# Attention front end: RoPE combine and k split moved from GpSimd to VectorE, fewer marker increments in the VectorE norm chains, shorter score-to-exp lag

A Trainium2 kernel in raw Bass, reviewed for correctness before it was run.

## The reference

~~~python
import numpy as np
import jax
import jax.numpy as jnp
def _softmax(x, axis=-1):
    return jax.nn.softmax(x, axis=axis)
def _gelu(x):
    return jax.nn.gelu(x, approximate=True)
def _silu(x):
    return jax.nn.silu(x)
def _sigmoid(x):
    return jax.nn.sigmoid(x)
def _layernorm(x, axis=-1, eps=1e-05):
    m = jnp.mean(x, axis=axis, keepdims=True)
    v = jnp.var(x, axis=axis, keepdims=True)
    return (x - m) / jnp.sqrt(v + eps)
def _scatter_add(tgt, idx, src, axis=0):
    return tgt.at[idx].add(src)
def _segment_sum(src, seg, n):
    return jax.ops.segment_sum(src, seg, n)
kernel_name = 'mk_seq_postln_d1_jaxref_r4_3487b8'
def setup_inputs(seed: int=0):
    np.random.seed(seed)
    _w = jnp.asarray
    def _L0_attn_setup():
        import jax, jax.numpy as jnp
        import numpy as np
        N_HEAD = 16
        LATENT = 32
        def _rotate_half(x):
            xe = x[..., ::2]
            xo = x[..., 1::2]
            return jnp.stack((-xo, xe), axis=-1).reshape(x.shape)
        def _rope_tables(T, latent_dim, dtype):
            inv_freq = 1.0 / 10000.0 ** (jnp.arange(0, latent_dim, 2, dtype=jnp.float32) / latent_dim)
            t = jnp.arange(T, dtype=jnp.float32)
            freqs = jnp.outer(t, inv_freq)
            cos = jnp.repeat(jnp.cos(freqs), 2, axis=-1)[:, :latent_dim]
            sin = jnp.repeat(jnp.sin(freqs), 2, axis=-1)[:, :latent_dim]
            return (cos.astype(dtype), sin.astype(dtype))
        key = jax.random.key(seed)
        ks = jax.random.split(key, 14)
        C = 256
        hd = C // N_HEAD
        L = LATENT
        s = 0.02
        return {'x': jax.random.normal(ks[0], (4, 512, C), jnp.float32), 'c_attn_w': jax.random.normal(ks[1], (3 * C, C), jnp.float32) * s, 'c_attn_b': jnp.zeros((3 * C,), jnp.float32), 'q2l_w': jax.random.normal(ks[2], (L, hd), jnp.float32) * s, 'q2l_b': jnp.zeros((L,), jnp.float32), 'kv2l_w': jax.random.normal(ks[3], (L, hd), jnp.float32) * s, 'kv2l_b': jnp.zeros((L,), jnp.float32), 'l2o_w': jax.random.normal(ks[4], (hd, L), jnp.float32) * s, 'l2o_b': jnp.zeros((hd,), jnp.float32), 'wqk_w': jax.random.normal(ks[5], (L, L), jnp.float32) * s, 'wqk_b': jnp.zeros((L,), jnp.float32), 'cproj_w': jax.random.normal(ks[6], (C, C), jnp.float32) * s, 'cproj_b': jnp.zeros((C,), jnp.float32)}
    _L0_attn_in = _L0_attn_setup()
    def _L0_ffn_setup():
        import jax, jax.numpy as jnp
        import numpy as np
        B, N, D = (4, 1024, 256)
        E, S, F = (16, 64, 512)
        DO = 256
        EPS = 1e-05
        def _layernorm(x, g, b):
            mu = jnp.mean(x, axis=-1, keepdims=True)
            var = jnp.mean(jnp.square(x - mu), axis=-1, keepdims=True)
            return (x - mu) * jax.lax.rsqrt(var + EPS) * g + b
        key = jax.random.key(seed)
        ks = jax.random.split(key, 8)
        d = {'x': jax.random.normal(ks[0], (B, N, D), dtype=jnp.float32), 'norm_g': jnp.ones((D,), jnp.float32), 'norm_b': jnp.zeros((D,), jnp.float32), 'slot_g': jnp.ones((D,), jnp.float32), 'slot_b': jnp.zeros((D,), jnp.float32), 'scale': jnp.ones((1,), jnp.float32), 'slot_embeds': jax.random.normal(ks[1], (E, S, D), jnp.float32) / np.sqrt(D), 'Wg': jax.random.normal(ks[2], (E, D, F), jnp.float32) * np.sqrt(2.0 / (D + F)), 'bg': jnp.zeros((E, F), jnp.float32), 'Wu': jax.random.normal(ks[3], (E, D, F), jnp.float32) * np.sqrt(2.0 / (D + F)), 'bu': jnp.zeros((E, F), jnp.float32), 'Wd': jax.random.normal(ks[4], (E, F, DO), jnp.float32) * np.sqrt(2.0 / (F + DO)), 'bd': jnp.zeros((E, DO), jnp.float32)}
        return d
    _L0_ffn_in = _L0_ffn_setup()
    _d = {'L0_attn_x': _L0_attn_in['x'], 'L0_attn_c_attn_w': _L0_attn_in['c_attn_w'], 'L0_attn_c_attn_b': _L0_attn_in['c_attn_b'], 'L0_attn_q2l_w': _L0_attn_in['q2l_w'], 'L0_attn_q2l_b': _L0_attn_in['q2l_b'], 'L0_attn_kv2l_w': _L0_attn_in['kv2l_w'], 'L0_attn_kv2l_b': _L0_attn_in['kv2l_b'], 'L0_attn_l2o_w': _L0_attn_in['l2o_w'], 'L0_attn_l2o_b': _L0_attn_in['l2o_b'], 'L0_attn_wqk_w': _L0_attn_in['wqk_w'], 'L0_attn_wqk_b': _L0_attn_in['wqk_b'], 'L0_attn_cproj_w': _L0_attn_in['cproj_w'], 'L0_attn_cproj_b': _L0_attn_in['cproj_b'], 'L0_ffn_norm_g': _L0_ffn_in['norm_g'], 'L0_ffn_norm_b': _L0_ffn_in['norm_b'], 'L0_ffn_slot_g': _L0_ffn_in['slot_g'], 'L0_ffn_slot_b': _L0_ffn_in['slot_b'], 'L0_ffn_scale': _L0_ffn_in['scale'], 'L0_ffn_slot_embeds': _L0_ffn_in['slot_embeds'], 'L0_ffn_Wg': _L0_ffn_in['Wg'], 'L0_ffn_bg': _L0_ffn_in['bg'], 'L0_ffn_Wu': _L0_ffn_in['Wu'], 'L0_ffn_bu': _L0_ffn_in['bu'], 'L0_ffn_Wd': _L0_ffn_in['Wd'], 'L0_ffn_bd': _L0_ffn_in['bd']}
    _x0 = _d['L0_attn_x']
    _d['L0_attn_x'] = jax.random.normal(jax.random.fold_in(jax.random.key(seed), 1), (8, 512, 256), dtype=_x0.dtype)
    del _x0
    return _d
def reference(L0_attn_x, L0_attn_c_attn_w, L0_attn_c_attn_b, L0_attn_q2l_w, L0_attn_q2l_b, L0_attn_kv2l_w, L0_attn_kv2l_b, L0_attn_l2o_w, L0_attn_l2o_b, L0_attn_wqk_w, L0_attn_wqk_b, L0_attn_cproj_w, L0_attn_cproj_b, L0_ffn_norm_g, L0_ffn_norm_b, L0_ffn_slot_g, L0_ffn_slot_b, L0_ffn_scale, L0_ffn_slot_embeds, L0_ffn_Wg, L0_ffn_bg, L0_ffn_Wu, L0_ffn_bu, L0_ffn_Wd, L0_ffn_bd):
    def _L0_attn_ref(x, c_attn_w, c_attn_b, q2l_w, q2l_b, kv2l_w, kv2l_b, l2o_w, l2o_b, wqk_w, wqk_b, cproj_w, cproj_b):
        import jax, jax.numpy as jnp
        import numpy as np
        N_HEAD = 16
        LATENT = 32
        def _rotate_half(x):
            xe = x[..., ::2]
            xo = x[..., 1::2]
            return jnp.stack((-xo, xe), axis=-1).reshape(x.shape)
        def _rope_tables(T, latent_dim, dtype):
            inv_freq = 1.0 / 10000.0 ** (jnp.arange(0, latent_dim, 2, dtype=jnp.float32) / latent_dim)
            t = jnp.arange(T, dtype=jnp.float32)
            freqs = jnp.outer(t, inv_freq)
            cos = jnp.repeat(jnp.cos(freqs), 2, axis=-1)[:, :latent_dim]
            sin = jnp.repeat(jnp.sin(freqs), 2, axis=-1)[:, :latent_dim]
            return (cos.astype(dtype), sin.astype(dtype))
        B, T, C = x.shape
        H = N_HEAD
        hd = C // H
        L = q2l_w.shape[0]
        qkv = x @ c_attn_w.T + c_attn_b
        q, k, v = jnp.split(qkv, 3, axis=2)
        def heads(t):
            return t.reshape(B, T, H, hd).transpose(0, 2, 1, 3)
        q, k, v = (heads(q), heads(k), heads(v))
        q_lat = q @ q2l_w.T + q2l_b
        k_lat = k @ kv2l_w.T + kv2l_b
        v_lat = v @ kv2l_w.T + kv2l_b
        cos, sin = _rope_tables(T, L, x.dtype)
        cos = cos[None, None]
        sin = sin[None, None]
        q_lat = q_lat * cos + _rotate_half(q_lat) * sin
        k_lat = k_lat * cos + _rotate_half(k_lat) * sin
        q_for_k = q_lat @ wqk_w.T + wqk_b
        att = jnp.einsum('bhql,bhkl->bhqk', q_for_k, k_lat) * L ** (-0.5)
        causal = jnp.tril(jnp.ones((T, T), dtype=bool))
        att = jnp.where(causal[None, None], att, -jnp.inf)
        att = jax.nn.softmax(att, axis=-1)
        y_lat = jnp.einsum('bhqk,bhkl->bhql', att, v_lat)
        y = y_lat @ l2o_w.T + l2o_b
        y = y.transpose(0, 2, 1, 3).reshape(B, T, C)
        return y @ cproj_w.T + cproj_b
    def _L0_ffn_ref(x, norm_g, norm_b, slot_g, slot_b, scale, slot_embeds, Wg, bg, Wu, bu, Wd, bd):
        import jax, jax.numpy as jnp
        import numpy as np
        B, N, D = (4, 1024, 256)
        E, S, F = (16, 64, 512)
        DO = 256
        EPS = 1e-05
        def _layernorm(x, g, b):
            mu = jnp.mean(x, axis=-1, keepdims=True)
            var = jnp.mean(jnp.square(x - mu), axis=-1, keepdims=True)
            return (x - mu) * jax.lax.rsqrt(var + EPS) * g + b
        x = _layernorm(x, norm_g, norm_b)
        se = _layernorm(slot_embeds, slot_g, slot_b) * scale
        logits = jnp.einsum('bnd,esd->bnes', x, se)
        dispatch = jax.nn.softmax(logits, axis=1)
        combine = jax.nn.softmax(logits.reshape(x.shape[0], x.shape[1], -1), axis=-1)
        slots = jnp.einsum('bnd,bnes->besd', x, dispatch)
        gate = jax.nn.gelu(jnp.einsum('besd,edf->besf', slots, Wg) + bg[None, :, None, :], approximate=False)
        up = jnp.einsum('besd,edf->besf', slots, Wu) + bu[None, :, None, :]
        eout = jnp.einsum('besf,efo->beso', gate * up, Wd) + bd[None, :, None, :]
        eout = eout.reshape(eout.shape[0], -1, eout.shape[-1])
        return jnp.einsum('bns,bso->bno', combine, eout)
    x = L0_attn_x
    x = _layernorm(x + _L0_attn_ref(x, L0_attn_c_attn_w, L0_attn_c_attn_b, L0_attn_q2l_w, L0_attn_q2l_b, L0_attn_kv2l_w, L0_attn_kv2l_b, L0_attn_l2o_w, L0_attn_l2o_b, L0_attn_wqk_w, L0_attn_wqk_b, L0_attn_cproj_w, L0_attn_cproj_b), axis=-1)
    x = _layernorm(x + _L0_ffn_ref(x, L0_ffn_norm_g, L0_ffn_norm_b, L0_ffn_slot_g, L0_ffn_slot_b, L0_ffn_scale, L0_ffn_slot_embeds, L0_ffn_Wg, L0_ffn_bg, L0_ffn_Wu, L0_ffn_bu, L0_ffn_Wd, L0_ffn_bd), axis=-1)
    return x
_drawn_inputs = setup_inputs
def setup_inputs(seed=0):
    import zlib
    import numpy as np
    out = dict(_drawn_inputs(seed))
    spreads = {'L0_attn_c_attn_b': (0.0, 0.8),
     'L0_attn_q2l_b': (0.0, 0.8),
     'L0_attn_kv2l_b': (0.0, 0.8),
     'L0_attn_l2o_b': (0.0, 0.1),
     'L0_attn_wqk_b': (0.0, 0.8),
     'L0_attn_cproj_b': (0.0, 0.1),
     'L0_ffn_norm_g': (1.0, 0.2),
     'L0_ffn_norm_b': (0.0, 0.1),
     'L0_ffn_slot_g': (1.0, 0.2),
     'L0_ffn_slot_b': (0.0, 0.1),
     'L0_ffn_bg': (0.0, 0.1),
     'L0_ffn_bu': (0.0, 0.1),
     'L0_ffn_bd': (0.0, 0.1)}
    factors = {'L0_attn_c_attn_w': 8.0,
     'L0_attn_q2l_w': 8.0,
     'L0_attn_kv2l_w': 8.0,
     'L0_attn_l2o_w': 8.0,
     'L0_attn_wqk_w': 8.0}
    for name, (base, spread) in spreads.items():
        noise = np.random.default_rng([zlib.crc32(name.encode()), seed]).standard_normal(out[name].shape)
        drawn = base * np.exp(spread * noise) if base else spread * noise
        out[name] = jnp.asarray(drawn.astype(out[name].dtype))
    for name, factor in factors.items():
        out[name] = (out[name] * factor).astype(out[name].dtype)
    return out
~~~

## The kernel before

This version passed the check below.

Parts that the change does not touch are left out, as marked.

~~~python
import concourse.bass as bass
from concourse import mybir
B, T, C = 8, 512, 256
H, HD, L = 16, 16, 32
E, S, F, DO = 16, 64, 512, 256
P = 128
GH = P // L
G = H // GH
NT = T // P
NC = C // P
NS = E * S // P
NF = F // P
NP = E // 2
TERMS = 3
KS_ROWS = TERMS * L
EPS = 1e-5
SCALE = float(L) ** -0.5
MASKED = -1e30
RSQRT_MAGIC = 1597463007.0
NEWTON = 3
RING = 3
ST_LAG = 13
def batch_schedule():
    steps = [("xT",), ("qk", 0), ("qk", 1), ("v",), ("latent", 0), ("latent", 1), ("wqk", 0), ("wqk", 1)]
    units = 2 * NT * G
    for u in range(units + ST_LAG + 6):
        if u in (2, 10):
            steps.append(("latent", u // 8 + 2))
        if u in (7, 15):
            steps.append(("wqk", u // 8 + 2))
        if u < units:
            steps.append(("max", u // 8, u % 8 // 2, u % 2))
        if u >= 9 and (u - 9) % 8 == 0 and (u - 9) // 8 < G:
            steps.append(("negmax", (u - 9) // 8))
        v = u - ST_LAG
        if 0 <= v < units:
            steps.append(("exp", v // 8, v % 8 // 2, v % 2))
        w = v - 2
        if w >= 0 and w % 2 == 1 and w < units:
            steps.append(("pv", w // 8, w % 8 // 2))
            if w % 8 == 7:
                steps.append(("y", w // 8))
        if v - 5 >= 0 and (v - 5) % 8 == 7 and (v - 5) // 8 < G:
# ... lines 44 to 50 left out
PAIR_STEPS = ("xT", "qk", "v", "latent", "max", "exp", "cproj", "zT", "s1", "s2", "d", "c2", "slots")
MISC_STEPS = ("wqk", "negmax", "ynorm")
def block_kernel(nc, a, out):
    f32, f32r, bf16, i32 = mybir.dt.float32, mybir.dt.float32r, mybir.dt.bfloat16, mybir.dt.int32
    ALU, ACT, AX = mybir.AluOpType, mybir.ActivationFunctionType, mybir.AxisListType
# ... lines 56 to 58 left out
    PAIRS = len(pair_no)
    FILLS = [len(range(r, PAIRS, RING)) for r in range(RING)]
    x1_dram = nc.dram_tensor("x1_dram", (B, P, NT * C), f32).ap()
    c2_dram = nc.dram_tensor("c2_dram", (B, P, NS * T), f32).ap()
    sl_dram = nc.dram_tensor("sl_dram", (E, P, NC, B, S), f32).ap()
    KB = 1024
# ... lines 65 to 185 left out
    ring = [nc.alloc_psum_tensor(f"ring{r}", [P, 2, 512], f32) for r in range(RING)]
    misc = nc.alloc_psum_tensor("misc", [P, 512], f32)
    ybank = nc.alloc_psum_tensor("ybank", [P, 512], f32)
# ... lines 189 to 225 left out
    out_ready, out_stored = sem("out_ready"), sem("out_stored")
    def slot(step):
        return pair_no[step] % RING
    def fill_count(b, step, done=1):
        return b * FILLS[slot(step)] + pair_no[step] // RING + done
    def misc_count(b, step, done=1):
# ... lines 232 to 234 left out
    GBD_DVE, BIAS_DVE, SE_NORM_DVE, SE_DVE, SETUP_DVE = 1, 3, 26, 29, 32
    SETUP_ACT, SETUP_PE = NC, 5
    SETUP_LOADS = 16 * (13 + 3 * (P // HD) + 3 * GH)
    SETUP_LOADS2 = 16 * (2 * (P // HD) + GH + H + 1)
    BATCH_CHAIN, COMBINE_CHAIN = 42, 26
    HIGHS = 1 + 2 * NC + 2 * (NS // 2)
# ... lines 241 to 243 left out
    EXPERT_FILLS = len(expert_steps) // RING
# ... lines 245 to 251 left out
    def mm3(dst, lh, ll, rh, rl, first, last):
        nc.tensor.matmul(dst, lh, rh, start=first, stop=False)
        nc.tensor.matmul(dst, ll, rh, start=False, stop=False)
        return nc.tensor.matmul(dst, lh, rl, start=False, stop=last)
    def fp(ap):
        return ap.bitcast(f32)
    def apart(engine):
        engine.sem_inc(waited, 1)
    def repeat(engine, round_, n):
# ... lines 261 to 263 left out
    with nc.Block() as block:
        @block.sync
        def _(sp):
# ... lines 267 to 301 left out
            def batch(b):
                sp.wait_ge(drained[slot(("slots", 1))], b * FILLS[slot(("slots", 1))])
                apart(sp)
                for i in range(2):
# ... lines 306 to 311 left out
                for st in steps:
                    if st[0] == "wqk":
                        g, src = st[1], stg[st[1] % 2]
                        sp.wait_ge(misc_drained, misc_count(b, st))
                        apart(sp)
                        sp.wait_ge(k_low, b * G + g + 1)
                        apart(sp)
                        for h in range(GH):
# ... lines 320 to 324 left out
                            )):
                                dst, part = qks[n * L:(n + 1) * L, g, h, :, :], src[rows, w, :]
                                sp.dma_start(fp(dst), fp(part)).then_inc(stacked[g], 16)
                    elif st[0] == "negmax":
                        g = st[1]
                        sp.wait_ge(misc_drained, misc_count(b, st))
                        apart(sp)
                        for h in range(GH):
                            sp.dma_start(fp(qks[KS_ROWS:KS_ROWS + 2, g, h, 0, :]),
                                         fp(mts[g % 2][2 * h:2 * h + 2, :])).then_inc(max_placed[g], 16)
                    elif st[0] == "cproj":
                        sp.wait_ge(x1_ready, b + 1)
                        apart(sp)
                        sp.dma_start(x1_dram[b, :, :], x1[:, :, :]).then_inc(x1_stored, 16)
                    elif st[0] == "c2":
                        n = st[1]
                        sp.wait_ge(drained[slot(st)], fill_count(b, st))
                        apart(sp)
                        sp.dma_start(c2_dram[b, :, 2 * n * T:2 * (n + 1) * T], c2s[n % 2][:, :, :]).then_inc(c2_stored[n % 2], 16)
                    elif st[0] == "slots":
                        n = st[1]
                        sp.wait_ge(drained[slot(st)], fill_count(b, st))
                        apart(sp)
                        for d in range(NC):
# ... lines 349 to 387 left out
            def combine(q, i, more):
                b = 2 * q + i
                if more:
# ... lines 391 to 397 left out
                    else:
                        sp.wait_ge(out_ready, 2 * q)
                        apart(sp)
                    load_batch(b + 1, 1 - i)
                sp.wait_ge(out_ready, b + 1)
                apart(sp)
                sp.dma_start(out[b, :, :].rearrange("(n p) c -> p n c", p=P), y3[i][:, :, :]).then_inc(out_stored, 16)
            load_batch(0, 0)
# ... lines 406 to 411 left out
            sp.wait_ge(out_stored, B * 16)
        @block.gpsimd
        def _(pool):
            nc.gpsimd.memset(wl[:, :, :], 0.0).then_inc(pool_ready, 1)
            nc.gpsimd.memset(wq[:, :], 0.0).then_inc(pool_ready, 1)
            nc.gpsimd.memset(cw[:, :, :], 0.0).then_inc(pool_ready, 1)
            nc.gpsimd.memset(ident[:, :], 0.0).then_inc(pool_ready, 1)
            nc.gpsimd.memset(identb[:, :], 0.0).then_inc(pool_ready, 1)
            nc.gpsimd.memset(maskb[:, :], 0.0).then_inc(pool_ready, 1)
            nc.gpsimd.memset(pick[:, :], 0.0).then_inc(pool_ready, 1)
            nc.gpsimd.memset(ones[:, :], 1.0).then_inc(pool_ready, 1)
            nc.gpsimd.memset(va[:, :, :, :], 1.0).then_inc(pool_ready, 1)
            nc.gpsimd.memset(ones2[:, :], 1.0).then_inc(pool_ready, 1)
            pool.wait_ge(pool_ready, 10)
            for m in (ident, identb):
                nc.gpsimd.affine_select(out=m[:, :], in_=m[:, :], compare_op=ALU.not_equal, fill=1.0, base=0,
                                        pattern=[[-1, P]], channel_multiplier=1).then_inc(pool_ready, 1)
            nc.gpsimd.affine_select(out=maskb[:, :], in_=maskb[:, :], compare_op=ALU.is_ge, fill=MASKED, base=0,
                                    pattern=[[-1, P]], channel_multiplier=1).then_inc(pool_ready, 1)
            nc.gpsimd.affine_select(out=pick[:, :], in_=pick[:, :], compare_op=ALU.not_equal, fill=1.0, base=-HD,
                                    pattern=[[-L, GH], [0, L]], channel_multiplier=1).then_inc(pool_ready, 1)
            pool.wait_ge(setup_dve, GBD_DVE)
            g3 = gbd[:, :].rearrange("p (h o) -> p h o", o=HD)
            nc.gpsimd.affine_select(out=g3, in_=g3, compare_op=ALU.is_ge, fill=0.0, base=0,
                                    pattern=[[-HD, P // HD], [0, HD]], channel_multiplier=1).then_inc(pool_ready, 1)
            pool.wait_ge(pool_ready, 15)
            nc.gpsimd.affine_select(out=g3, in_=g3, compare_op=ALU.is_ge, fill=0.0, base=HD - 1,
                                    pattern=[[HD, P // HD], [0, HD]], channel_multiplier=-1).then_inc(pool_ready, 1)
            def batch(b):
                last_use = fill_count(b, ("cproj",)) - FILLS[slot(("cproj",))]
                pool.wait_ge(drained[slot(("cproj",))], max(last_use, 0) if isinstance(b, int) else last_use)
                pool.dma_start(x[:, :, :], a["x"][b, :, :].rearrange("(n p) c -> p n c", p=P)).then_inc(x_loaded, 16)
                for st in steps:
                    if st[0] == "wqk":
                        g = st[1]
                        pool.wait_ge(shuffled, b * G + g + 1)
                        nc.gpsimd.tensor_tensor(out=rot[:, :, :], in0=rot[:, :, :], in1=sin2, op=ALU.mult).then_inc(sined, 1)
                        pool.wait_ge(sined, b * G + g + 1)
                        pool.wait_ge(drained[slot(("latent", g))], fill_count(b, ("latent", g)))
                        nc.gpsimd.tensor_tensor(out=rope[:, :, :], in0=rope[:, :, :], in1=rot[:, :, :], op=ALU.add).then_inc(roped, 1)
                        pool.wait_ge(k_high, b * G + g + 1)
                        nc.gpsimd.tensor_tensor(out=stg[g % 2][:, 3, :], in0=rope[:, 1, :], in1=fp(stg[g % 2][:, 2, :]),
                                                op=ALU.subtract).then_inc(k_low, 1)
                    elif st[0] == "exp" and st[3] == 1:
                        g, j = st[1:3]
                        pool.wait_ge(drained[slot(("exp", g, j, 0))], fill_count(b, ("exp", g, j, 0)))
                        pool.wait_ge(drained[slot(st)], fill_count(b, st))
                        apart(pool)
                        m = pt[j % 2][:, :, 0:P]
                        nc.gpsimd.affine_select(out=m, in_=m, compare_op=ALU.is_ge, fill=0.0, base=0,
                                                pattern=[[0, GH], [1, P]], channel_multiplier=-1).then_inc(masked, 1)
                    elif st[0] == "zT":
                        pool.wait_ge(z_high, b + 1)
                        nc.gpsimd.tensor_tensor(out=zl[:, :, :], in0=z[:, :, :], in1=fp(zh[:, :, :]), op=ALU.subtract).then_inc(z_low, 1)
                    elif st[0] == "c1norm":
                        n = st[1]
                        pool.wait_ge(cs_recip, b * NT + n + 1)
                        apart(pool)
                        nc.gpsimd.tensor_scalar(out=c1[:, n, :], in0=c1[:, n, :], scalar1=RCS[:, n:n + 1], scalar2=None,
                                                op0=ALU.mult).then_inc(c1_ready, 1)
            repeat(pool, batch, B)
            def split_low(p, i):
                n = 2 * p + i
                pool.wait_ge(w_high, n * 4 + 3)
                pool.wait_ge(w_loaded[i], (p + 1) * 80)
                nc.gpsimd.tensor_tensor(out=wul[i][:, :, :], in0=wu[i][:, :, :], in1=fp(wuh[i][:, :, :]), op=ALU.subtract).then_inc(w_low_pool, 1)
            def expert(p, i, more):
                if more:
                    split_low(p + i, 1 - i)
                for f in range(NF):
                    n = (2 * p + i) * NF + f
                    pool.wait_ge(hid_high, n + 1)
                    nc.gpsimd.tensor_tensor(out=hl[:, f, :], in0=hid[f % 2][:, :], in1=fp(hh[:, f, :]), op=ALU.subtract).then_inc(hid_low, 1)
            split_low(0, 0)
            def pair(p):
                for i in range(2):
                    expert(p, i, True)
            repeat(pool, pair, NP - 1)
            expert(NP - 1, 0, True)
            expert(NP - 1, 1, False)
            def combine_two(q):
                for i in range(2):
                    b = 2 * q + i
                    pool.wait_ge(eo_high, b + 1)
                    nc.gpsimd.tensor_tensor(out=eol[i][:, :, :], in0=eo[:, :, b, :], in1=fp(eoh[i][:, :, :]), op=ALU.subtract).then_inc(eo_low, 1)
            repeat(pool, combine_two, B // 2)
        @block.scalar
        def _(act):
# ... lines 500 to 502 left out
            def batch(b):
                for st in steps:
# ... lines 505 to 507 left out
                    if st[0] == "xT":
                        act.wait_ge(full, fill_count(b, st))
                        nc.scalar.activation(xth[:, :, :], tile[:, :, :], ACT.Copy).then_inc(high, 1)
                    elif st[0] == "qk":
                        act.wait_ge(full, fill_count(b, st))
                        for m in range(NC):
                            n = NC * st[1] + m
                            nc.scalar.activation(qth[:, n, :], tile[:, m, :], ACT.Identity, bias=bqk[:, n:n + 1]).then_inc(high, 1)
                    elif st[0] == "latent":
                        g = st[1]
                        act.wait_ge(full, fill_count(b, st))
                        act.wait_ge(shuffled, b * G + g)
                        if g == 0:
# ... lines 521 to 523 left out
                    elif st[0] == "wqk":
                        g = st[1]
                        s = stg[g % 2]
                        act.wait_ge(stacked[(g + 2) % G], (b + (g >= 2)) * 3 * GH * 16)
                        act.wait_ge(roped, b * G + g + 1)
                        nc.scalar.activation(s[:, 2, :], rope[:, 1, :], ACT.Copy).then_inc(k_high, 1)
                        act.wait_ge(misc_filled, misc_count(b, st))
                        nc.scalar.activation(s[:, 1, :], misc[:, :], ACT.Identity, bias=bwq[:, 0:1]).then_inc(q_high, 1)
# ... lines 532 to 536 left out
                    elif st[0] == "exp":
                        g, j, hp = st[1:]
                        n = T - j * P
                        act.wait_ge(full, fill_count(b, st))
                        nc.scalar.activation(pt[j % 2][:, 2 * hp:2 * hp + 2, 0:n], tile[:, :, 0:n], ACT.Exp, scale=SCALE).then_inc(empty, 1)
                    elif st[0] == "y":
# ... lines 543 to 546 left out
                    elif st[0] == "zT":
                        act.wait_ge(z_ready, b + 1)
                        nc.scalar.activation(zh[:, :, :], z[:, :, :], ACT.Copy).then_inc(z_high, 1)
                        act.wait_ge(empty, fill_count(b, st))
                        nc.scalar.activation(xnh[:, :, :], xn[:, :, :], ACT.Copy).then_inc(xn_high, 1)
                    elif st[0] == "s1":
# ... lines 553 to 564 left out
                    elif st[0] == "d":
                        n = st[1]
                        act.wait_ge(full, fill_count(b, st))
                        dst = dh[:, :, n % 2 * 256:n % 2 * 256 + 256].rearrange("p n (k s) -> p k n s", k=2)
                        for k in range(2):
                            nc.scalar.activation(dst[:, k], tile[:, k, :].rearrange("p (n s) -> p n s", n=NT), ACT.Copy).then_inc(high, 1)
                    elif st[0] == "c2":
                        n = st[1]
                        act.wait_ge(full, fill_count(b, st))
                        act.wait_ge(c2_stored[n % 2], (b * 2 + n // 2) * 16)
                        nc.scalar.activation(c2s[n % 2][:, :, :], tile[:, :, :], ACT.Copy).then_inc(empty, 1)
                    elif st[0] == "slots":
                        n = st[1]
                        act.wait_ge(full, fill_count(b, st))
                        act.wait_ge(sl_stored, (b * 2 + n) * NC * 16)
                        for d in range(NC):
# ... lines 581 to 640 left out
        def _(dve):
# ... lines 642 to 660 left out
            for c in range(NC):
                link(nc.vector.tensor_copy(w3h[:, c, 0:2 * C], w3[:, c, 0:2 * C]))
                link(nc.vector.tensor_tensor(out=w3l[:, c, 0:2 * C], in0=w3[:, c, 0:2 * C], in1=fp(w3h[:, c, 0:2 * C]), op=ALU.subtract))
            dve.wait_ge(loaded2, SETUP_LOADS2)
            link(nc.vector.tensor_copy(wlh[:, :, :], wl[:, :, :]))
            link(nc.vector.tensor_tensor(out=wll[:, :, :], in0=wl[:, :, :], in1=fp(wlh[:, :, :]), op=ALU.subtract))
            dve.wait_ge(setup_pe, 2)
            link(nc.vector.tensor_copy(w3h[:, :, 2 * C:3 * C], ring[0][:, :, 0:C]))
            link(nc.vector.tensor_tensor(out=w3l[:, :, 2 * C:3 * C], in0=ring[0][:, :, 0:C], in1=fp(w3h[:, :, 2 * C:3 * C]), op=ALU.subtract))
            dve.wait_ge(setup_pe, 3)
            link(nc.vector.tensor_copy(bv[:, :], ring[1][:, 0, 0:C]))
# ... lines 672 to 678 left out
            for n in range(NS):
                last = nc.vector.tensor_scalar(out=se[:, n, :], in0=se[:, n, :], scalar1=meanvar[:, n, 0:1], scalar2=ny[:, n:n + 1],
                                               op0=ALU.subtract, op1=ALU.mult)
            link(last)
            assert count[0] == SE_NORM_DVE
            link(nc.vector.tensor_scalar(out=sg[:, :], in0=sg[:, :], scalar1=ss[:, 0:1], scalar2=None, op0=ALU.mult))
            link(nc.vector.tensor_scalar(out=sb_[:, :], in0=sb_[:, :], scalar1=ss[:, 0:1], scalar2=None, op0=ALU.mult))
            for c in range(NC):
                dve.wait_ge(setup_pe, 4 + c)
                src = (ring[2], ring[0])[c]
                link(nc.vector.tensor_scalar(out=seT[:, c, :].rearrange("p (k s) -> p k s", k=2), in0=src[:, :, :],
                                             scalar1=sg[:, c:c + 1], scalar2=sb_[:, c:c + 1], op0=ALU.mult, op1=ALU.add))
                assert count[0] == SE_DVE + c
            for c in range(NC):
                dve.wait_ge(setup_act, c + 1)
                link(nc.vector.tensor_tensor(out=sel_[:, c, :], in0=seT[:, c, :], in1=fp(seh[:, c, :]), op=ALU.subtract))
            assert count[0] == SETUP_DVE, count[0]
            def batch(b):
                chain = [0]
                def blink(ins):
                    chain[0] += 1
                    ins.then_inc(dve_chain, 1)
                    dve.wait_ge(dve_chain, b * BATCH_CHAIN + chain[0])
                    apart(dve)
                def norm(src, dst, nmean, n):
                    for k in range(n):
                        last = nc.vector.bn_stats(stats[:, k, :], src[:, k, :])
                    blink(last)
                    for k in range(n):
                        last = nc.vector.bn_aggr(meanvar[:, k, :], stats[:, k, :])
                    blink(last)
                    rsqrt(blink, meanvar[:, 0:n, 1], nv[:, 0:n], ny[:, 0:n], nt_[:, 0:n])
                    for k in range(n):
                        last = nc.vector.tensor_scalar(out=dst[:, k, :], in0=src[:, k, :], scalar1=meanvar[:, k, 0:1],
                                                       scalar2=ny[:, k:k + 1], op0=ALU.subtract, op1=ALU.mult)
                    return last
                for st in steps:
                    if st[0] in PAIR_STEPS:
                        tile = ring[slot(st)]
                        full, empty = filled[slot(st)], drained[slot(st)]
                    if st[0] == "xT":
                        dve.wait_ge(high, b * HIGHS + 1)
                        nc.vector.tensor_tensor(out=xtl[:, :, :], in0=tile[:, :, :], in1=fp(xth[:, :, :]), op=ALU.subtract).then_inc(empty, 1)
                    elif st[0] == "qk":
                        dve.wait_ge(high, b * HIGHS + 1 + NC * (st[1] + 1))
                        for m in range(NC):
                            n = NC * st[1] + m
                            last = nc.vector.scalar_tensor_tensor(out=qtl[:, n, :], in0=tile[:, m, :], scalar=bqk[:, n:n + 1],
                                                                  in1=fp(qth[:, n, :]), op0=ALU.add, op1=ALU.subtract)
                        last.then_inc(empty, 1)
                    elif st[0] == "v":
                        dve.wait_ge(full, fill_count(b, st))
                        for k in range(2):
                            last = nc.vector.tensor_tensor(
                                out=va[:, 2 * k:2 * k + 2, :, 0:HD],
                                in0=tile[:, k, :].rearrange("p (t h o) -> p t h o", t=2, o=HD),
                                in1=bcast(bv[:, :].rearrange("p (h o) -> p h o", o=HD).unsqueeze(1), [P, 2, H, HD]), op=ALU.add)
                        last.then_inc(empty, 1)
                    elif st[0] == "latent":
                        g = st[1]
                        dve.wait_ge(lat_biased, (b * G + g + 1) * 2)
                        dve.wait_ge(roped, b * G + g)
                        apart(dve)
                        nc.vector.stream_shuffle(rot[:, :, :], lat[:, :, :], [i ^ 1 for i in range(L)]).then_inc(shuffled, 1)
                        dve.wait_ge(k_low, b * G + g)
                        if g:
                            dve.wait_ge(misc_filled, misc_count(b, ("wqk", g - 1)))
                        for w in range(2):
                            last = nc.vector.scalar_tensor_tensor(out=rope[:, w, :], in0=tile[:, w, :], scalar=blat[:, w:w + 1],
                                                                  in1=cos[:, :], op0=ALU.add, op1=ALU.mult)
                        last.then_inc(empty, 1)
                    elif st[0] == "wqk":
                        g = st[1]
                        dve.wait_ge(q_high, b * G + g + 1)
                        nc.vector.scalar_tensor_tensor(out=stg[g % 2][:, 0, :], in0=misc[:, :], scalar=bwq[:, 0:1],
                                                       in1=fp(stg[g % 2][:, 1, :]), op0=ALU.add, op1=ALU.subtract).then_inc(misc_drained, 1)
                    elif st[0] == "max":
                        g, i, hp = st[1:]
                        dve.wait_ge(full, fill_count(b, st))
                        nc.vector.tensor_reduce(out=mx[:, g, i, 2 * hp:2 * hp + 2], in_=tile[:, :, 0:(i + 1) * P], axis=AX.X,
                                                op=ALU.max).then_inc(empty, 1)
                    elif st[0] == "negmax":
                        g = st[1]
                        dve.wait_ge(drained[slot(("max", g, NT - 1, 1))], fill_count(b, ("max", g, NT - 1, 1)))
                        dve.wait_ge(drained[slot(("max", g, NT - 1, 0))], fill_count(b, ("max", g, NT - 1, 0)))
                        dve.wait_ge(drained[slot(("max", g, NT - 2, 1))], fill_count(b, ("max", g, NT - 2, 1)))
                        blink(nc.vector.tensor_scalar(out=negmax[:, g, :, :, 0].bitcast(f32r), in0=mx[:, g, :, :], scalar1=-1.0,
                                                      scalar2=None, op0=ALU.mult))
                        nc.vector.scalar_tensor_tensor(out=negmax[:, g, :, :, 1].bitcast(f32r), in0=mx[:, g, :, :], scalar=-1.0,
                                                       in1=negmax[:, g, :, :, 0], op0=ALU.mult, op1=ALU.subtract).then_inc(neg_ready, 1)
                    elif st[0] == "ynorm":
                        g = st[1]
                        dve.wait_ge(misc_filled, misc_count(b, st))
                        nc.vector.reciprocal(rc[:, :], misc[:, :]).then_inc(misc_drained, 1)
                        dve.wait_ge(misc_drained, misc_count(b, st))
                        nc.vector.tensor_tensor(out=yn[:, g, :], in0=ys[:, :], in1=rc[:, :], op=ALU.mult).then_inc(y_normed, 1)
                    elif st[0] == "cproj":
                        dve.wait_ge(full, fill_count(b, st))
                        nc.vector.tensor_tensor(out=x1[:, :, :].rearrange("p (k t) c -> p k (t c)", k=2), in0=tile[:, :, :],
                                                in1=x[:, :, :].rearrange("p (k t) c -> p k (t c)", k=2), op=ALU.add).then_inc(empty, 1)
                        dve.wait_ge(empty, fill_count(b, st))
                        norm(x1, x1, 0, NT).then_inc(x1_ready, 1)
                        dve.wait_ge(x1_ready, b + 1)
                        norm(x1, z, 0, NT).then_inc(z_ready, 1)
                    elif st[0] == "zT":
                        dve.wait_ge(full, fill_count(b, st))
                        for c in range(NC):
                            last = nc.vector.tensor_scalar(out=xn[:, c, :], in0=tile[:, c, :], scalar1=ng[:, c:c + 1], scalar2=nb_[:, c:c + 1],
                                                           op0=ALU.mult, op1=ALU.add)
                        last.then_inc(empty, 1)
                        dve.wait_ge(xn_high, b + 1)
                        nc.vector.tensor_tensor(out=xnl[:, :, :], in0=xn[:, :, :], in1=fp(xnh[:, :, :]), op=ALU.subtract).then_inc(xn_low, 1)
                    elif st[0] == "s1":
                        n = st[1]
                        dve.wait_ge(full, fill_count(b, st))
                        blink(nc.vector.tensor_reduce(out=M1[:, n:n + 1], in_=tile[:, :, :], axis=AX.XY, op=ALU.max))
                        nc.vector.tensor_scalar(out=M1[:, n:n + 1], in0=M1[:, n:n + 1], scalar1=-1.0, scalar2=None, op0=ALU.mult).then_inc(s1_max, 1)
                    elif st[0] == "c1norm":
                        n = st[1]
                        src = ("s1", n)
                        dve.wait_ge(drained[slot(src)], fill_count(b, src))
                        nc.vector.reciprocal(RCS[:, n:n + 1], CS[:, n:n + 1]).then_inc(cs_recip, 1)
                    elif st[0] == "s2":
                        n = st[1]
                        dve.wait_ge(full, fill_count(b, st))
                        m = M2[:, 2 * n:2 * n + 2]
                        blink(nc.vector.tensor_reduce(out=m, in_=tile[:, :, :], axis=AX.X, op=ALU.max))
                        nc.vector.tensor_scalar(out=m, in0=m, scalar1=-1.0, scalar2=None, op0=ALU.mult).then_inc(s2_max, 1)
                    elif st[0] == "e2norm":
                        n = st[1]
                        src = ("s2", n)
                        dve.wait_ge(drained[slot(src)], fill_count(b, src))
                        blink(nc.vector.reciprocal(RES[:, 2 * n:2 * n + 2], ES[:, 2 * n:2 * n + 2]))
                        for k in range(2):
# ... lines 813 to 815 left out
                    elif st[0] == "d":
# ... lines 817 to 819 left out
                        for k in range(2):
                            last = nc.vector.tensor_tensor(out=dl[:, :, cols].rearrange("p n (k s) -> p k n s", k=2)[:, k],
                                                           in0=tile[:, k, :].rearrange("p (n s) -> p n s", n=NT),
                                                           in1=fp(dh[:, :, cols]).rearrange("p n (k s) -> p k n s", k=2)[:, k], op=ALU.subtract)
                        last.then_inc(empty, 1)
                assert chain[0] == BATCH_CHAIN, chain[0]
# ... lines 826 to 829 left out
            def split_low(p, i, k):
                dve.wait_ge(w_high, (2 * p + i) * 4 + k + 1)
                nc.vector.tensor_tensor(out=lows[i][k][:, :, :], in0=raw[i][k][:, :, :], in1=fp(highs[i][k][:, :, :]),
                                        op=ALU.subtract).then_inc(w_low, 1)
            def expert(p, i, more):
                for f in range(NF):
# ... lines 836 to 839 left out
                    nc.vector.scalar_tensor_tensor(out=hid[f % 2][:, :], in0=ring[eslot(st)][:, 1, :], scalar=bias_e[i][:, NF + f:NF + f + 1],
                                                   in1=gate[f % 2][:, :], op0=ALU.add, op1=ALU.mult).then_inc(drained[eslot(st)], 1)
                    if more and f != 2:
                        split_low(p + i, 1 - i, f)
                if i == 1:
                    for k in range(2):
                        st = ("eo", k)
                        dve.wait_ge(filled[eslot(st)], ecount(p, st))
                        nc.vector.tensor_copy(eo[:, p, 4 * k:4 * k + 4, :].rearrange("p (k b) o -> p k (b o)", k=2),
                                              ring[eslot(st)][:, :, :]).then_inc(drained[eslot(st)], 1)
            for k in (0, 1, 3):
                split_low(0, 0, k)
            def pair(p):
                for i in range(2):
                    expert(p, i, True)
            repeat(dve, pair, NP - 1)
            expert(NP - 1, 0, True)
            expert(NP - 1, 1, False)
            def combine_two(q):
                chain = [0]
                def clink(ins):
                    chain[0] += 1
                    ins.then_inc(dve_chain, 1)
                    dve.wait_ge(dve_chain, B * BATCH_CHAIN + q * COMBINE_CHAIN + chain[0])
                    apart(dve)
                for i in range(2):
                    b = 2 * q + i
                    for k in range(NS // 2):
                        dve.wait_ge(c2_high, b * (NS // 2) + k + 1)
                        nc.vector.tensor_tensor(out=c2l[i][:, 2 * k:2 * k + 2, :], in0=c2[:, 2 * k:2 * k + 2, :],
                                                in1=fp(c2h[i][:, 2 * k:2 * k + 2, :]), op=ALU.subtract).then_inc(c2_low, 1)
                    dve.wait_ge(filled[i], ccount(q, i))
                    dve.wait_ge(x1_loaded, (b + 1) * 16)
                    dve.wait_ge(out_stored, 2 * q * 16)
                    y = y3[i]
                    nc.vector.tensor_tensor(out=y[:, :, :].rearrange("p (k t) c -> p k (t c)", k=2), in0=ring[i][:, :, :],
                                            in1=x1b[i][:, :, :].rearrange("p (k t) c -> p k (t c)", k=2), op=ALU.add).then_inc(drained[i], 1)
                    dve.wait_ge(drained[i], ccount(q, i))
                    for k in range(NT):
                        last = nc.vector.bn_stats(st3[:, k, :], y[:, k, :])
                    clink(last)
                    for k in range(NT):
                        last = nc.vector.bn_aggr(mv3[:, k, :], st3[:, k, :])
                    clink(last)
                    rsqrt(clink, mv3[:, :, 1], v3[:, :], r3_[:, :], t3[:, :])
                    for k in range(NT):
                        last = nc.vector.tensor_scalar(out=y[:, k, :], in0=y[:, k, :], scalar1=mv3[:, k, 0:1], scalar2=r3_[:, k:k + 1],
                                                       op0=ALU.subtract, op1=ALU.mult)
                    last.then_inc(out_ready, 1)
                assert chain[0] == COMBINE_CHAIN, chain[0]
            repeat(dve, combine_two, B // 2)
        @block.tensor
        def _(pe):
            pe.wait_ge(loaded, SETUP_LOADS)
            nc.tensor.matmul(misc[:, 0:P], kvr[:, :], l2r[:, :], start=True, stop=True).then_inc(setup_pe, 1)
            pe.wait_ge(pool_ready, 16)
            for c in range(NC):
                for m in range(NC):
                    last = nc.tensor.matmul(ring[0][:, c, m * P:(m + 1) * P], wv[:, m, c * P:(c + 1) * P], gbd[:, :], start=True, stop=True)
            last.then_inc(setup_pe, 1)
            pe.wait_ge(setup_dve, BIAS_DVE)
            for m in range(NC):
                dst = ring[1][:, 0, m * P:(m + 1) * P]
# ... lines 903 to 913 left out
            def batch(b):
                for st in steps:
                    if st[0] in PAIR_STEPS:
                        tile = ring[slot(st)]
                        full, empty = filled[slot(st)], drained[slot(st)]
                        pe.wait_ge(empty, fill_count(b, st, 0))
                    elif st[0] in MISC_STEPS:
                        pe.wait_ge(misc_drained, misc_count(b, st, 0))
                    def ready(src):
                        pe.wait_ge(drained[slot(src)], fill_count(b, src))
                    if st[0] == "xT":
                        pe.wait_ge(x_loaded, (b + 1) * 16)
# ... lines 926 to 954 left out
                    elif st[0] == "wqk":
                        pe.wait_ge(roped, b * G + st[1] + 1)
                        nc.tensor.matmul(misc[:, :], wq[:, :], rope[:, 0, :], start=True, stop=True).then_inc(misc_filled, 1)
                    elif st[0] == "max":
                        g, i, hp = st[1:]
# ... lines 960 to 1102 left out
def kernel(**inputs):
# ... lines 1104 to 1112 left out
    arrays = {
        "x": n["x"], "c_attn_w": n["c_attn_w"], "w_attn_t": n["c_attn_w"].T,
        "b_qk": blocks(n["c_attn_b"][0:2 * C]), "b_v": blocks(n["c_attn_b"][2 * C:3 * C]),
        "cos_t": np.tile(np.cos(angle), (GH, 1)), "sin_t": np.tile(np.sin(angle) * sign, (GH, 1)),
# ... lines 1117 to 1125 left out
    aps = {k: nc.dram_tensor(f"in_{k}", v.shape, mybir.dt.from_np(v.dtype), kind="ExternalInput").ap() for k, v in arrays.items()}
    out = nc.dram_tensor("out", (B, T, C), mybir.dt.float32, kind="ExternalOutput").ap()
# ... lines 1128 to 1131 left out
~~~

## The change

The change takes the rotary add and the low part of k off GpSimd and runs them on VectorE in the `wqk` step, leaving GpSimd only the multiplication by sine. It keeps the `apart` marker in the VectorE chains only ahead of `bn_aggr`, so that each chained instruction costs one sequencer instruction less. It also lowers `ST_LAG` from 13 to 11, so that the exponentials of a group follow its maxima two units sooner.

~~~diff
--- before.py
+++ after.py
@@ -18,9 +18,9 @@
 MASKED = -1e30
 RSQRT_MAGIC = 1597463007.0
 NEWTON = 3
 RING = 3
-ST_LAG = 13
+ST_LAG = 11
 def batch_schedule():
     steps = [("xT",), ("qk", 0), ("qk", 1), ("v",), ("latent", 0), ("latent", 1), ("wqk", 0), ("wqk", 1)]
     units = 2 * NT * G
     for u in range(units + ST_LAG + 6):
@@ -445,14 +445,8 @@
                     if st[0] == "wqk":
                         g = st[1]
                         pool.wait_ge(shuffled, b * G + g + 1)
                         nc.gpsimd.tensor_tensor(out=rot[:, :, :], in0=rot[:, :, :], in1=sin2, op=ALU.mult).then_inc(sined, 1)
-                        pool.wait_ge(sined, b * G + g + 1)
-                        pool.wait_ge(drained[slot(("latent", g))], fill_count(b, ("latent", g)))
-                        nc.gpsimd.tensor_tensor(out=rope[:, :, :], in0=rope[:, :, :], in1=rot[:, :, :], op=ALU.add).then_inc(roped, 1)
-                        pool.wait_ge(k_high, b * G + g + 1)
-                        nc.gpsimd.tensor_tensor(out=stg[g % 2][:, 3, :], in0=rope[:, 1, :], in1=fp(stg[g % 2][:, 2, :]),
-                                                op=ALU.subtract).then_inc(k_low, 1)
                     elif st[0] == "exp" and st[3] == 1:
                         g, j = st[1:3]
                         pool.wait_ge(drained[slot(("exp", g, j, 0))], fill_count(b, ("exp", g, j, 0)))
                         pool.wait_ge(drained[slot(st)], fill_count(b, st))
@@ -698,13 +692,13 @@
                 def blink(ins):
                     chain[0] += 1
                     ins.then_inc(dve_chain, 1)
                     dve.wait_ge(dve_chain, b * BATCH_CHAIN + chain[0])
-                    apart(dve)
                 def norm(src, dst, nmean, n):
                     for k in range(n):
                         last = nc.vector.bn_stats(stats[:, k, :], src[:, k, :])
                     blink(last)
+                    apart(dve)
                     for k in range(n):
                         last = nc.vector.bn_aggr(meanvar[:, k, :], stats[:, k, :])
                     blink(last)
                     rsqrt(blink, meanvar[:, 0:n, 1], nv[:, 0:n], ny[:, 0:n], nt_[:, 0:n])
@@ -748,8 +742,14 @@
                                                                   in1=cos[:, :], op0=ALU.add, op1=ALU.mult)
                         last.then_inc(empty, 1)
                     elif st[0] == "wqk":
                         g = st[1]
+                        dve.wait_ge(sined, b * G + g + 1)
+                        dve.wait_ge(drained[slot(("latent", g))], fill_count(b, ("latent", g)))
+                        nc.vector.tensor_tensor(out=rope[:, :, :], in0=rope[:, :, :], in1=rot[:, :, :], op=ALU.add).then_inc(roped, 1)
+                        dve.wait_ge(k_high, b * G + g + 1)
+                        nc.vector.tensor_tensor(out=stg[g % 2][:, 3, :], in0=rope[:, 1, :], in1=fp(stg[g % 2][:, 2, :]),
+                                                op=ALU.subtract).then_inc(k_low, 1)
                         dve.wait_ge(q_high, b * G + g + 1)
                         nc.vector.scalar_tensor_tensor(out=stg[g % 2][:, 0, :], in0=misc[:, :], scalar=bwq[:, 0:1],
                                                        in1=fp(stg[g % 2][:, 1, :]), op0=ALU.add, op1=ALU.subtract).then_inc(misc_drained, 1)
                     elif st[0] == "max":
@@ -860,9 +860,8 @@
                 def clink(ins):
                     chain[0] += 1
                     ins.then_inc(dve_chain, 1)
                     dve.wait_ge(dve_chain, B * BATCH_CHAIN + q * COMBINE_CHAIN + chain[0])
-                    apart(dve)
                 for i in range(2):
                     b = 2 * q + i
                     for k in range(NS // 2):
                         dve.wait_ge(c2_high, b * (NS // 2) + k + 1)
@@ -877,8 +876,9 @@
                     dve.wait_ge(drained[i], ccount(q, i))
                     for k in range(NT):
                         last = nc.vector.bn_stats(st3[:, k, :], y[:, k, :])
                     clink(last)
+                    apart(dve)
                     for k in range(NT):
                         last = nc.vector.bn_aggr(mv3[:, k, :], st3[:, k, :])
                     clink(last)
                     rsqrt(clink, mv3[:, :, 1], v3[:, :], r3_[:, :], t3[:, :])
~~~

## The check

The check is the build for the chip, then a run in the instruction-level simulator with its race detector on. The run must end, and the outputs must be finite and agree with the reference within bounds. The ways it can end:

A. it passes
B. a data race: two accesses to the same memory (SBUF, PSUM or DRAM) that nothing orders, a PSUM bank conflict among them
C. a semaphore race: a wait that different increments can meet, or an increment or clear that is not ordered with a wait and can change what the wait sees
D. deadlock or hang: instructions wait on each other for ever, whether the build finds the cycle, the simulator stops, or the run times out
E. NaN or inf turns up in an output or on the way
F. wrong values: finite, but they differ from the reference by more than the check allows
G. a read of memory that was never written or still holds another tile's data, or an access out of bounds
H. the build refuses the kernel: no space, an operand or instruction that the hardware rules do not allow, or a check of the builder such as low-precision accumulation
I. the chip stops the program with an error

## The review, before the run

**Moved RoPE add and k split (least trust).** `roped` and `k_low` used to be incremented by GpSimd. GpSimd has no `latent` branch, so it reached `wqk` 0 without passing `latent` 1. Both increments now sit in VectorE's `wqk` branch, so every VectorE wait on them must come later in VectorE's own program order.

The schedule's opening line ends with `("latent", 0), ("latent", 1), ("wqk", 0), ("wqk", 1)`. The `latent` branch is unchanged and holds `dve.wait_ge(roped, b * G + g)` ahead of `stream_shuffle`, then `dve.wait_ge(k_low, b * G + g)`. For g > 0 it also waits on `misc_filled` for `wqk` g-1.

Trace with b = 0 and G = 4:
- VectorE, `latent` 0: waits for `roped >= 0`, shuffles (`shuffled` = 1), waits for `k_low >= 0`, writes `rope` and drains the slot.
- GpSimd, `wqk` 0: `shuffled >= 1` holds, so it multiplies and `sined` = 1. It then stops in `wqk` 1 at `shuffled >= 2`.
- ScalarE, `latent` 1: needs `shuffled >= 1`, which holds, so `lat_biased` can reach 4. It then stops in `wqk` 0 at `roped >= 1`.
- PE: runs the `latent` 1 matmuls, then stops in `wqk` 0 at `pe.wait_ge(roped, b * G + st[1] + 1)`, which is `roped >= 1`.
- VectorE, `latent` 1: `lat_biased >= 4` holds, then it waits for `roped >= 1`.

The only increment of `roped` left is the VectorE add in `("wqk", 0)`, which stands after `("latent", 1)` in the same in-order stream. VectorE therefore waits for an instruction it has not reached. SP waits in `wqk` 0 for `misc_drained`, which VectorE would give later in that same branch. No engine can move.

The next two waits in `latent` 1, `k_low >= 1` and `misc_filled` for `wqk` 0, would block in the same way. Dropping the `roped` wait alone would not help. The order would have to be latent 0, wqk 0, latent 1, wqk 1. The visible schedule does not do that, and the diff does not touch it. Groups 2 and 3 are safe: `latent` 2 comes after `wqk` 1, and `latent` 3 (u = 10) after `wqk` 2 (u = 7).

**Data ordering of the moved code.** This part is sound. `sined` orders `rot`. The `drained` wait orders the two writes of `rope` before the add. `k_high` comes from ScalarE after its own `roped` wait, so it also orders VectorE's read of `rope[:, 1, :]`. Reuse of `stg[g % 2][:, 3, :]` is covered by ScalarE's `stacked` wait before `k_high`.

**Chain markers.** `blink` and `clink` still increment and wait on `dve_chain`. The Trainium skill's VectorE page says that a same-engine read after write needs a semaphore, and that wait remains. The number of links is unchanged, so `BATCH_CHAIN` 42 and `COMBINE_CHAIN` 26 still hold. No wait on `waited` is visible. The marker seems to keep a wait off certain instructions. It stays before `bn_aggr` and `stream_shuffle`, while visible `tensor_scalar`, `tensor_reduce` and `reciprocal` calls already followed loop waits without it. A builder refusal is possible but unlikely.

**ST_LAG = 11.** `negmax` of group g is emitted at u = 8g + 9 and its first `exp` at u = 8g + 11, so the order holds. The number of pair steps, and so `FILLS`, does not change. `pair_no` and the misc counts appear to be derived from the schedule.

**Shapes, dtypes, numerics.** The two moved operations keep their operands and the same arithmetic. Nothing new is read unwritten, and neither operation touches PSUM.

**What would show first.** The setup chains use `link`, which the diff does not change. Before the stall in batch 0 VectorE reaches no `blink`, and no `exp`. The self-wait comes before any other changed code can matter.

Chances: A 3%, B 2%, C 1%, D 89%, E 0.5%, F 1%, G 0.5%, H 2.5%, I 0.5%.

Forecast: D

## The result

The version deadlocked.

~~~text
DeadlockException: Deadlock detected!
simulate(): machine quiescent with 13 timeline(s) still parked — deadlock:
  core 0 I-1287: parked on SemWait { wait: SyncWait { sync_type: semaphore, id: 121, ant_name: Some("roped"), wait_mode: sem_ge_imm, wait_value: Some(1), wait_reg: None }, receive_overhead_ns: 8 }
  core 0 I-1289: parked on DeviceAcquire { device: Engine { engine: Activation, component: WAIT_STAGE }, role: OTHER, parts: DeviceParts { mask: 65535, mode: 0 } }
  core 0 I-1291: parked on DeviceAcquire { device: Engine { engine: Activation, component: WAIT_STAGE }, role: OTHER, parts: DeviceParts { mask: 65535, mode: 0 } }
  core 0 I-2210: parked on SemWait { wait: SyncWait { sync_type: semaphore, id: 121, ant_name: Some("roped"), wait_mode: sem_ge_imm, wait_value: Some(1), wait_reg: None }, receive_overhead_ns: 11 }
  core 0 I-285: parked on SemWait { wait: SyncWait { sync_type: semaphore, id: 113, ant_name: Some("misc_drained"), wait_mode: sem_ge_imm, wait_value: Some(1), wait_reg: None }, receive_overhead_ns: 0 }
  core 0 I-3664: parked on DeviceAcquire { device: Engine { engine: PE, component: WAIT_STAGE }, role: OTHER, parts: DeviceParts { mask: 65535, mode: 0 } }
  core 0 I-3664: parked on SemWait { wait: SyncWait { sync_type: semaphore, id: 121, ant_name: Some("roped"), wait_mode: sem_ge_imm, wait_value: Some(1), wait_reg: None }, receive_overhead_ns: 29 }
  core 0 I-3666: parked on DeviceAcquire { device: Engine { engine: PE, component: WAIT_STAGE }, role: OTHER, parts: DeviceParts { mask: 65535, mode: 0 } }
  core 0 I-862: parked on SemWait { wait: SyncWait { sync_type: semaphore, id: 119, ant_name: Some("shuffled"), wait_mode: sem_ge_imm, wait_value: Some(2), wait_reg: None }, receive_overhead_ns: 35 }
  core 0 I-864: parked on DeviceAcquire { device: Engine { engine: Pool, component: WAIT_STAGE }, role: OTHER, parts: DeviceParts { mask: 65535, mode: 0 } }
  core 0 I-867: parked on DeviceAcquire { device: Engine { engine: Pool, component: WAIT_STAGE }, role: OTHER, parts: DeviceParts { mask: 65535, mode: 0 } }
  Core 0: DVE waits for an instruction of its own.
  The program has branches, so an instruction said to be still to come may never run.
  Core 0: DVE is stuck at I-2210 (EventSemaphore, just before kernel.py:736): roped (Sem121) is 0 and must be >= 1. DVE I-2218 (TensorTensor, kernel.py:748) would add 1, but comes 6 instructions after this wait, on the same engine; 7 more instructions would add to it.
[cut]
~~~

## The repair

A later version passed the same check. Against the failing version:

~~~diff
--- before.py
+++ after.py
@@ -15,19 +15,19 @@
 KS_ROWS = TERMS * L
 EPS = 1e-5
 SCALE = float(L) ** -0.5
 MASKED = -1e30
 RSQRT_MAGIC = 1597463007.0
 NEWTON = 3
 RING = 3
 ST_LAG = 11
 def batch_schedule():
-    steps = [("xT",), ("qk", 0), ("qk", 1), ("v",), ("latent", 0), ("latent", 1), ("wqk", 0), ("wqk", 1)]
+    steps = [("xT",), ("qk", 0), ("qk", 1), ("v",), ("latent", 0), ("wqk", 0), ("latent", 1), ("wqk", 1)]
     units = 2 * NT * G
     for u in range(units + ST_LAG + 6):
         if u in (2, 10):
             steps.append(("latent", u // 8 + 2))
         if u in (7, 15):
             steps.append(("wqk", u // 8 + 2))
         if u < units:
             steps.append(("max", u // 8, u % 8 // 2, u % 2))
         if u >= 9 and (u - 9) % 8 == 0 and (u - 9) // 8 < G:
~~~

## Why

**The fault.** The change moved the only increments of `roped` and `k_low` into VectorE's `wqk` branch. VectorE's `latent` branch still waits for both, and the schedule line `("latent", 0), ("latent", 1), ("wqk", 0), ("wqk", 1)` was left as it stood.

In code order on VectorE, for batch 0:
- `latent` 0: `dve.wait_ge(roped, b * G + g)` asks for 0 and passes. The shuffle makes `shuffled` 1.
- `latent` 1: the same line asks for 0 * 4 + 1 = 1.
- `wqk` 0: the `tensor_tensor` with `.then_inc(roped, 1)` would give that 1.

The waiter stands before the first instruction that could satisfy it, in one in-order stream. The tool says so: I-2210 needs `roped` >= 1, the value is 0, and I-2218 "comes 6 instructions after this wait, on the same engine".

In the version that passed, GpSimd gave the increment. GpSimd has no `latent` branch, so it came to `wqk` 0 while VectorE was in `latent` 1.

**The other parked engines follow from it.**
- GpSimd has done its `wqk` 0 multiply, which is now all it does there, and waits in `wqk` 1 for `shuffled` >= 2. VectorE's second shuffle stands behind I-2210.
- ScalarE and PE are in `wqk` 0 and wait for `roped` >= 1.
- SP is in `wqk` 0 and waits for `misc_drained` >= 1, which VectorE gives at the end of its own `wqk` 0.

The remaining entries are parked on `WAIT_STAGE` for Activation, PE and Pool. Most appear to be instructions queued at those engines behind such a wait; I-3664 is listed both this way and on its own `roped` wait.

**Why the wait cannot simply go.** `rot` and `rope` have no group index. The wait on `roped` keeps the shuffle of `latent` 1 from overwriting `rot` before the add of `wqk` 0 reads it. The waits on `k_low` and on `misc_filled` protect `rope` from the writes of `latent` 1 while `wqk` 0 still reads it. With the waits removed, `latent` 1 would destroy the operands of `wqk` 0. With only the `roped` wait removed, VectorE's wait for `k_low` >= 1 would still stand ahead of its own `wqk` 0, which also gives `k_low` (not run).

**The repair.** It changes one line of the schedule, to `("latent", 0), ("wqk", 0), ("latent", 1), ("wqk", 1)`. VectorE now runs the add, the subtraction and the q split of `wqk` 0 before `latent` 1, so `roped` and `k_low` are 1 when asked for. PE has by then filled `misc`, since the q split waits for `q_high`, which ScalarE gives after `misc_filled`.

All engines whose loops are printed walk the same list. ScalarE's `latent` 1 asks for `shuffled` >= 1, which `latent` 0 gives. `wqk` is a `MISC_STEPS` entry, so swapping it with `latent` 1 changes neither the order of the pair steps nor the order of the two `wqk` steps. This cures the cycle and keeps every wait.

**Unrelated.** The repair leaves `ST_LAG = 11`, the moved VectorE code and the removed `apart` calls as they were, and that version passes. None of them is a second fault for this check.

**Not settled.** No run shows what the new order costs in time. PE now reaches `latent` 1 only after its `wqk` 0 matmul has waited for `roped`, so some overlap is probably lost. Giving `rot` and `rope` two buffers and loosening the waits might keep the old order (not run).

## On a chip

Yes, it would hang: VectorE would wait on a semaphore that only later instructions of its own stream raise. The Trainium skill's page "Debugging Trainium Hangs" lists an unsatisfiable set of semaphore waits as a cause of hangs, and the skill describes VectorE's queue as in-order. No chip run is shown.

## The review in hindsight

The forecast and the cause were both right. The deciding step was to ask, for each moved increment, where its waits now stand in the receiving engine's own order: "every VectorE wait on them must come later in VectorE's own program order". Setting that against the schedule line gave `roped >= 1` in `latent` 1 ahead of the add in `wqk` 0. The stopping points traced for VectorE, GpSimd, ScalarE, PE and SP all match the tool's list.

The review also named the order that the repair uses, and rightly said that dropping the `roped` wait alone would not help. It left out the data reason: `rot` and `rope` are single buffers, so VectorE's `latent` 1 may not write them before `wqk` 0 has consumed them. That would have shown that the waits are needed and, as long as the buffers stay single and the work stays on VectorE, that the schedule line is the place to change. The doubts about `ST_LAG` and the chain markers were judged correctly, as the later passing version keeps both changes.

## What to carry to other kernels

When work moves from one engine to another, list every semaphore it increments and find each wait on it in the receiving engine's stream. A wait that used to be met from another engine becomes a wait on oneself, and it must now come, in the order in which that engine executes (earlier loop trips included), after the increments it needs. If all engines walk one schedule list, check that list at its head as well as in its steady part: here groups 2 and 3 were already in a workable order and only the opening steps were not. Before loosening such a wait, see which single buffer it protects.
